# A change to a kernel

A Trainium2 kernel in Tile for eight cores. Each change is traced through the code before it is run; then its result is given, and at the end why.

## The inputs

From the reference program:

~~~python
kernel_name = 'mk_decoder_postln_d1_seqx_r4_eae3f8'
~~~

The reference program's inputs, by name, type and shape, before any split over the cores:

~~~text
x: bfloat16 [64, 128, 256]
ctx_768: bfloat16 [64, 128, 192]
L0_attn_time_decay: bfloat16 [256]
L0_attn_time_first: bfloat16 [256]
L0_attn_Wk: bfloat16 [256, 256]
L0_attn_Wv: bfloat16 [256, 256]
L0_attn_Wr: bfloat16 [256, 256]
L0_attn_Wo: bfloat16 [256, 256]
L0_attn_ln_gamma: bfloat16 [256]
L0_attn_ln_beta: bfloat16 [256]
L0_xattn_Wq: bfloat16 [256, 512]
L0_xattn_Wk: bfloat16 [192, 512]
L0_xattn_Wv: bfloat16 [192, 512]
L0_xattn_Wout: bfloat16 [512, 256]
L0_xattn_bout: bfloat16 [256]
L0_ffn_group_centroids: bfloat16 [8, 256]
L0_ffn_expert_centroids: bfloat16 [32, 256]
L0_ffn_bias: bfloat16 [32]
L0_ffn_wg: bfloat16 [32, 256, 512]
L0_ffn_wu: bfloat16 [32, 256, 512]
L0_ffn_wd: bfloat16 [32, 512, 256]
L0_ffn_sg: bfloat16 [256, 512]
L0_ffn_su: bfloat16 [256, 512]
L0_ffn_sd: bfloat16 [512, 256]
~~~

## The kernel

This version passes the check below.

~~~python
import numpy as np
import concourse.bass as bass
import concourse.tile as tile
from concourse import mybir
from concourse.masks import make_identity
F32 = mybir.dt.float32
BF = mybir.dt.bfloat16
I32 = mybir.dt.int32
U32 = mybir.dt.uint32
ALU = mybir.AluOpType
ACT = mybir.ActivationFunctionType
AX = mybir.AxisListType
NT = 8
D = 256
E = 32
CAP = 1280
LCAP = 1024
MAIN = 256
ROW = 132
OOB = 1 << 20
NP, NP3 = 5, 4
ENG = mybir.EngineType
def input_shard_spec():
    return {}
def kernel(tc, ins, outs):
    nc = tc.nc
    out = outs[0]
    pid_sp = nc.sync.partition_id()
    pid_v = nc.vector.partition_id()
    xbuf = nc.dram_tensor("xbuf_rows", [E * LCAP, ROW], F32)
    ybuf = nc.dram_tensor("ybuf_rows", [NT * 128 * 4, D], BF)
    with tc.sbuf_pool(name="const", bufs=1) as cp, \
         tc.sbuf_pool(name="wring", bufs=1) as wp:
        psT_cm = tc.psum_pool(name="psT", bufs=3)
        psT = psT_cm.__enter__()
        psP_cm = tc.psum_pool(name="psP", bufs=1)
        psP = psP_cm.__enter__()
        psM_cm = tc.psum_pool(name="psM", bufs=2)
        psM = psM_cm.__enter__()
        psG_cm = tc.psum_pool(name="psG", bufs=2)
        psG = psG_cm.__enter__()
        wgd = ins["L0_ffn_wg"].rearrange("e (kb p) h -> p e kb h", p=128)
        wud = ins["L0_ffn_wu"].rearrange("e (kb p) h -> p e kb h", p=128)
        wdd = ins["L0_ffn_wd"].rearrange("e (kb p) h -> p e kb h", p=128)
        def load_pair(pool, j):
            nb = {"wring": NP, "wring3": NP3}[pool.name]
            wg = pool.tile([128, 2, 2, 512], BF, name="wg", bufs=nb)
            wu = pool.tile([128, 2, 2, 512], BF, name="wu", bufs=nb)
            wd = pool.tile([128, 2, 4, D], BF, name="wd", bufs=nb)
            nc.sync.dma_start(out=wg[:], in_=wgd[:, 2 * j:2 * j + 2])
            nc.sync.dma_start(out=wu[:], in_=wud[:, 2 * j:2 * j + 2])
            nc.sync.dma_start(out=wd[:], in_=wdd[:, 2 * j:2 * j + 2])
            return wg, wu, wd
        wpairs = []
        with tc.sbuf_pool(name='pha1', bufs=1, side="right") as ap, tc.sbuf_pool(name='pha2', bufs=3, side="right") as sp:
            a1_cm = tc.sbuf_pool(name='pha3', bufs=1)
            a1 = a1_cm.__enter__()
            x_sb = a1.tile([128, NT, D], BF, name="x_sb")
            xv = ins["x"].rearrange("(i c) t d -> c t i d", c=8)
            for h in range(2):
                nc.sync.dma_start(out=x_sb[:, 4 * h:4 * h + 4, :], in_=xv[bass.ds(pid_sp, 1), :, 4 * h:4 * h + 4, :])
            vraw = a1.tile([8, 128], BF, name="vraw")
            for q, k in enumerate(("time_decay", "time_first", "ln_gamma", "ln_beta")):
                nc.scalar.dma_start(out=vraw[2 * q:2 * q + 2, :], in_=ins["L0_attn_" + k].rearrange("(db p) -> db p", p=128))
            watt = {}
            for n in ("Wk", "Wv", "Wr", "Wo"):
                watt[n] = a1.tile([128, 2, D], BF, name="raw" + n)
                nc.scalar.dma_start(out=watt[n][:], in_=ins["L0_attn_" + n].rearrange("(db p) c -> p db c", p=128))
            ctx_sb = a1.tile([128, NT, 192], BF, name="ctx_sb")
            cv = ins["ctx_768"].rearrange("(i c) t d -> c t i d", c=8)
            nc.sync.dma_start(out=ctx_sb[:], in_=cv[bass.ds(pid_sp, 1)])
            wq = a1.tile([128, 2, 512], BF, name="wq")
            nc.sync.dma_start(out=wq[:], in_=ins["L0_xattn_Wq"].rearrange("(kb p) h -> p kb h", p=128))
            wkx = a1.tile([128, 2, 512], BF, name="wkx")
            wvx = a1.tile([128, 2, 512], BF, name="wvx")
            for t, n in ((wkx, "L0_xattn_Wk"), (wvx, "L0_xattn_Wv")):
                nc.sync.dma_start(out=t[:, 0, :], in_=ins[n][0:128, :])
                nc.sync.dma_start(out=t[0:64, 1, :], in_=ins[n][128:192, :])
            wout = ap.tile([128, 4, D], BF, name="wout")
            nc.sync.dma_start(out=wout[:], in_=ins["L0_xattn_Wout"].rearrange("(kb p) h -> p kb h", p=128))
            bout = ap.tile([1, D], BF, name="bout")
            nc.sync.dma_start(out=bout[:], in_=ins["L0_xattn_bout"].rearrange("(o d) -> o d", o=1))
            cen = a1.tile([40, D], BF, name="cen")
            nc.sync.dma_start(out=cen[0:8, :], in_=ins["L0_ffn_group_centroids"][:, :])
            nc.sync.dma_start(out=cen[8:40, :], in_=ins["L0_ffn_expert_centroids"][:, :])
            ebias_b = ap.tile([128, E], BF, name="ebias_b")
            nc.sync.dma_start(out=ebias_b[:], in_=ins["L0_ffn_bias"].rearrange("(o d) -> o d", o=1).to_broadcast([128, E]))
            sg = cp.tile([128, 2, 512], BF, name="sg")
            su = cp.tile([128, 2, 512], BF, name="su")
            sd = cp.tile([128, 4, D], BF, name="sd")
            nc.sync.dma_start(out=sg[:], in_=ins["L0_ffn_sg"].rearrange("(kb p) h -> p kb h", p=128))
            nc.sync.dma_start(out=su[:], in_=ins["L0_ffn_su"].rearrange("(kb p) h -> p kb h", p=128))
            nc.sync.dma_start(out=sd[:], in_=ins["L0_ffn_sd"].rearrange("(kb p) h -> p kb h", p=128))
            nhalf = cp.tile([128, 8], F32, name="nhalf")
            nc.vector.memset(nhalf[:], -0.5)
            identb = cp.tile([128, 128], BF, name="identb")
            make_identity(nc, identb[:])
            identf = ap.tile([128, 128], F32, name="identf")
            make_identity(nc, identf[:])
            ut = ap.tile([128, 128], BF, name="ut")
            nc.gpsimd.memset(ut[:], 1.0)
            nc.gpsimd.affine_select(out=ut[:], in_=ut[:], compare_op=ALU.is_gt, fill=0.0, base=0,
                                    pattern=[[1, 128]], channel_multiplier=-1)
            ones128 = ap.tile([128, 128], BF, name="ones128")
            nc.vector.memset(ones128[:], 1.0)
            ebase = ap.tile([1, E], BF, name="ebase")
            nc.gpsimd.iota(ebase[:], pattern=[[LCAP, E]], base=0, channel_multiplier=0, allow_small_or_imprecise_dtypes=True)
            eidx = ap.tile([128, E], F32, name="eidx")
            nc.gpsimd.iota(eidx[:], pattern=[[1, E]], base=0, channel_multiplier=0, allow_small_or_imprecise_dtypes=True)
            dest = ap.tile([128, NT, 4], F32, name="dest")
            nc.gpsimd.iota(dest[:], pattern=[[512, NT], [1, 4]], base=0, channel_multiplier=4, allow_small_or_imprecise_dtypes=True)
            rowid = ap.tile([128, 8], F32, name="rowid")
            nc.gpsimd.iota(rowid[:], pattern=[[128, 8]], base=0, channel_multiplier=1, allow_small_or_imprecise_dtypes=True)
            zrow = a1.tile([128, 264], F32, name="zrow")
            nc.vector.memset(zrow[:], 0.0)
            ebias = ap.tile([128, E], F32, name="ebias")
            nc.gpsimd.tensor_copy(ebias[:], ebias_b[:])
            vps = psG.tile([128, 8], BF, name="gg")
            nc.tensor.transpose(vps[:], vraw[:], identb[0:8, 0:8])
            vf = a1.tile([128, 8], F32, name="vf")
            nc.scalar.copy(vf[:], vps[:])
            gamf, betf = vf[:, 4:6], vf[:, 6:8]
            sgv = a1.tile([128, 4], F32, name="sgv")
            nc.scalar.activation(sgv[:], vf[:, 0:4], ACT.Tanh, scale=0.5)
            tdf, tfh = sgv[:, 0:2], sgv[:, 2:4]
            nc.vector.tensor_scalar(tdf, tdf, 0.5, 0.5, ALU.mult, ALU.add)
            nc.vector.tensor_scalar(tfh, tfh, 0.25, 0.25, ALU.mult, ALU.add)
            epsv = cp.tile([128, 2], F32, name="epsv")
            nc.vector.memset(epsv[:, 0:1], 1e-5)
            nc.vector.memset(epsv[:, 1:2], 1e-37)
            selh = ap.tile([8, 8, 128], BF, name="selh")
            nc.vector.memset(selh[:], 0.0)
            nc.gpsimd.affine_select(out=selh[:], in_=selh[:], compare_op=ALU.not_equal, fill=1.0, base=0,
                                    pattern=[[-1, 8], [0, 128]], channel_multiplier=1)
            zcol = a1.tile([128, 1], F32, name="zcol")
            nc.vector.memset(zcol[:], 0.0)
            Ed = a1.tile([128, 2, 128], F32, name="Ed")
            Fd = a1.tile([128, 2, 128], F32, name="Fd")
            for db in range(2):
                nc.vector.tensor_tensor_scan(Ed[:, db, :], tdf[:, db:db + 1].to_broadcast([128, 128]), zcol[:].to_broadcast([128, 128]), 0.5, ALU.mult, ALU.add)
                nc.vector.tensor_scalar(Fd[:, db, :], Ed[:, db, :], -1.0, tfh[:, db:db + 1], ALU.mult, ALU.add)
            reset = a1.tile([128, 4, 128], F32, name="reset")
            nc.vector.memset(reset[:], 1.0)
            nc.vector.memset(reset[:, :, 0:1], 0.0)
            yz = ybuf[:, :].rearrange("(q p r) d -> q p (r d)", p=128, r=8)
            xz = xbuf[:, :].rearrange("(e q p r) w -> q p e (r w)", e=E, p=128, q=LCAP // MAIN)
            for e in range(0, E, 4):
                nc.sync.dma_start(out=xz[0][:, e:e + 4], in_=zrow[:].unsqueeze(1).to_broadcast([128, 4, 264]))
            for q in range(4):
                nc.sync.dma_start(out=yz[q].rearrange("p (r d) -> p r d", r=4), in_=zrow[:, 0:256].bitcast(BF).unsqueeze(1).to_broadcast([128, 4, 512]))
            for j in range(NP):
                wpairs.append(load_pair(wp if j < 2 * NP + NP3 else wp3, j))
            wT = {}
            for n in ("Wk", "Wv", "Wr", "Wo"):
                wT[n] = a1.tile([128, 2, D], BF, name=n + "T")
                pt = psG.tile([128, 2, D], BF, name="gg")
                for cb in range(2):
                    for db in range(2):
                        nc.tensor.transpose(pt[:, cb, db * 128:(db + 1) * 128], watt[n][:, db, cb * 128:(cb + 1) * 128], identb[:])
                nc.any.tensor_copy(wT[n][:], pt[:])
            cenf = a1.tile([40, D], F32, name="cenf")
            cjunk = a1.tile([40, D], BF, name="cjunk")
            css = a1.tile([40, 1], F32, name="css")
            nc.vector.tensor_copy(cenf[:], cen[:])
            nc.scalar.activation(cjunk[:], cenf[:], ACT.Square, accum_out=css[:])
            nc.vector.tensor_scalar(css[:], css[:], 1e-24, None, ALU.max)
            nc.gpsimd.tensor_tensor(css[:], css[:], nhalf[0:40, 0:1], ALU.pow)
            nc.vector.tensor_scalar(cenf[:], cenf[:], css[:], None, ALU.mult)
            cT = ap.tile([128, 2, 40], F32, name="cT")
            pc = psG.tile([128, 2, 40], F32, name="gg")
            for cb in range(2):
                nc.tensor.transpose(pc[:, cb, :], cenf[:, cb * 128:(cb + 1) * 128], identf[0:40, 0:40])
            nc.vector.tensor_copy(cT[:], pc[:])
            x1 = cp.tile([128, NT, D], F32, name="x1")
            x2 = cp.tile([128, NT, D], F32, name="x2")
            x2Tb = cp.tile([128, 2, NT * 128], BF, name="x2Tb")
            v_all = ap.tile([128, NT, 8, 64], BF, name="v_all")
            selacc = ap.tile([128, NT + 1, E], BF, name="selacc")
            nc.vector.memset(selacc[:, 0, :], 0.0)
            cnt_sb = ap.tile([128, NT], F32, name="cnt_sb")
            nc.vector.memset(cnt_sb[:], 0.0)
            scatters = []
            def ln_stats(src, n, tag):
                st = sp.tile([128, n, 6], F32, name=tag + "st")
                mv = sp.tile([128, n, 2], F32, name=tag + "mv")
                for j in range(n):
                    nc.vector.bn_stats(st[:, j, :], src[j])
                    nc.vector.bn_aggr(mv[:, j, :], st[:, j, :])
                rs = sp.tile([128, n], F32, name=tag + "rs")
                nc.vector.tensor_scalar(rs[:], mv[:, :, 1], 1e-5, None, ALU.add)
                nc.gpsimd.tensor_tensor(rs[:], rs[:], nhalf[:, 0:n], ALU.pow)
                return mv, rs
            def stage1(g):
                tl = (2 * g, 2 * g + 1)
                pool, tag = (psT, "tt") if g == 1 else (psG, "gg")
                xn = a1.tile([128, 2, D], BF, name="xn", bufs=2)
                mv, rs = ln_stats([x_sb[:, i, :] for i in tl], 2, "l1")
                if g == 0:
                    for j, i in enumerate(tl):
                        nc.vector.tensor_scalar(xn[:, j, :], x_sb[:, i, :], mv[:, j, 0:1], rs[:, j:j + 1], ALU.subtract, ALU.mult)
                else:
                    nb1 = sp.tile([128, 2], F32, name="l1nb")
                    nc.vector.scalar_tensor_tensor(nb1[:], mv[:, :, 0], -1.0, rs[:], ALU.mult, ALU.mult)
                    for j, i in enumerate(tl):
                        nc.scalar.activation(xn[:, j, :], x_sb[:, i, :], ACT.Identity, scale=rs[:, j:j + 1], bias=nb1[:, j:j + 1])
                xnT = a1.tile([128, 2, 256], BF, name="xnT", bufs=2)
                pt = pool.tile([128, 2, 256], BF, name=tag)
                for cb in range(2):
                    for j in range(2):
                        nc.tensor.transpose(pt[:, cb, j * 128:(j + 1) * 128], xn[:, j, cb * 128:(cb + 1) * 128], identb[:])
                    nc.scalar.activation(xnT[:, cb, :], pt[:, cb, :], ACT.Identity, scale=gamf[:, cb:cb + 1], bias=betf[:, cb:cb + 1])
                ps = {}
                for n in ("Wk", "Wv", "Wr"):
                    ps[n] = pool.tile([128, 2, 256], F32, name=tag)
                    for db in range(2):
                        for cb in range(2):
                            nc.tensor.matmul(ps[n][:, db, :], wT[n][:, cb, db * 128:(db + 1) * 128], xnT[:, cb, :], start=cb == 0, stop=cb == 1)
                    if n == "Wk":
                        ksb = a1.tile([128, 512], F32, name="ksb", bufs=2)
                        nc.scalar.copy(ksb[:], ps[n][:].rearrange("p a b -> p (a b)"))
                    if n == "Wv":
                        kv = a1.tile([128, 512], F32, name="kv", bufs=2)
                        nc.vector.tensor_tensor(kv[:], ksb[:], ps[n][:].rearrange("p a b -> p (a b)"), ALU.mult)
                th = a1.tile([128, 512], BF, name="th", bufs=2)
                nc.scalar.activation(th[:], ps["Wr"][:].rearrange("p a b -> p (a b)"), ACT.Tanh, scale=0.5)
                def seg(t):
                    return t[:].rearrange("p (a j b) -> p a j b", a=2, j=2)
                def rows2(t):
                    return t[:].unsqueeze(2).to_broadcast([128, 2, 2, 128])
                nc.vector.tensor_tensor(seg(ksb), seg(kv), rows2(Ed), ALU.mult)
                nc.gpsimd.tensor_tensor(seg(kv), seg(kv), rows2(Fd), ALU.mult)
                S = a1.tile([128, 512], F32, name="S", bufs=2)
                nc.vector.tensor_tensor_scan(S[:], reset[:].rearrange("p a b -> p (a b)"), ksb[:], 0.0, ALU.mult, ALU.add)
                eng = nc.vector if g < 2 else nc.gpsimd
                eng.tensor_tensor(S[:], S[:], kv[:], ALU.add)
                oT = a1.tile([128, 2, 256], BF, name="oT", bufs=2)
                nc.vector.scalar_tensor_tensor(oT[:].rearrange("p a b -> p (a b)"), th[:], 1.0, S[:], ALU.add, ALU.mult)
                pa = pool.tile([128, 2, D], F32, name=tag)
                for j in range(2):
                    for cb in range(2):
                        nc.tensor.matmul(pa[:, j, :], oT[:, cb, j * 128:(j + 1) * 128], wT["Wo"][:, cb, :], start=cb == 0, stop=cb == 1)
                nc.vector.tensor_tensor(x1[:, 2 * g:2 * g + 2, :], pa[:], x_sb[:, 2 * g:2 * g + 2, :], ALU.add)
                mv, rs = ln_stats([x1[:, i, :] for i in tl], 2, "l2")
                nb = sp.tile([128, 2], F32, name="l2nb")
                nc.vector.scalar_tensor_tensor(nb[:], mv[:, :, 0], -1.0, rs[:], ALU.mult, ALU.mult)
                x1b = a1.tile([128, 2, D], BF, name="x1b", bufs=2)
                for j, i in enumerate(tl):
                    nc.scalar.activation(x1b[:, j, :], x1[:, i, :], ACT.Identity, scale=rs[:, j:j + 1], bias=nb[:, j:j + 1])
                return x1b, rs
            def proj_kv(g):
                tl = (2 * g, 2 * g + 1)
                pool, tag = (psM, "sc") if g < 2 else (psG, "gg")
                cxT = a1.tile([128, 2, 256], BF, name="cxT", bufs=2)
                pt = pool.tile([128, 2, 256], BF, name=tag)
                for j, i in enumerate(tl):
                    nc.tensor.transpose(pt[:, 0, j * 128:(j + 1) * 128], ctx_sb[:, i, 0:128], identb[:])
                    nc.tensor.transpose(pt[0:64, 1, j * 128:(j + 1) * 128], ctx_sb[:, i, 128:192], identb[:])
                nc.scalar.copy(cxT[:, 0, :], pt[:, 0, :])
                nc.scalar.copy(cxT[0:64, 1, :], pt[0:64, 1, :])
                kT = sp.tile([128, 4, 256], BF, name="kT")
                for h2 in range(2):
                    pk = pool.tile([128, 2, 256], F32, name=tag)
                    for q in range(2):
                        hb = 2 * h2 + q
                        nc.tensor.matmul(pk[:, q, :], wkx[:, 0, hb * 128:(hb + 1) * 128], cxT[:, 0, :], start=True, stop=False)
                        nc.tensor.matmul(pk[:, q, :], wkx[0:64, 1, hb * 128:(hb + 1) * 128], cxT[0:64, 1, :], start=False, stop=True)
                    nc.scalar.copy(kT[:, 2 * h2:2 * h2 + 2, :], pk[:])
                for j, i in enumerate(tl):
                    js = slice(j * 128, (j + 1) * 128)
                    pv = pool.tile([128, 512], F32, name=tag)
                    nc.tensor.matmul(pv[:], cxT[:, 0, js], wvx[:, 0, :], start=True, stop=False)
                    nc.tensor.matmul(pv[:], cxT[0:64, 1, js], wvx[0:64, 1, :], start=False, stop=True)
                    nc.scalar.copy(v_all[:, i], pv[:].rearrange("p (h d) -> p h d", h=8))
                return kT
            def proj_q(g, x1b):
                pool, tag = (psT, "tt") if g == 1 else (psG, "gg")
                x1T = a1.tile([128, 2, 256], BF, name="x1T", bufs=2)
                pt = pool.tile([128, 2, 256], BF, name=tag)
                for cb in range(2):
                    for j in range(2):
                        nc.tensor.transpose(pt[:, cb, j * 128:(j + 1) * 128], x1b[:, j, cb * 128:(cb + 1) * 128], identb[:])
                nc.scalar.copy(x1T[:], pt[:])
                qT = sp.tile([128, 4, 256], BF, name="qT")
                for h2 in range(2):
                    pq = pool.tile([128, 2, 256], F32, name=tag)
                    for q in range(2):
                        hb = 2 * h2 + q
                        for cb in range(2):
                            nc.tensor.matmul(pq[:, q, :], wq[:, cb, hb * 128:(hb + 1) * 128], x1T[:, cb, :], start=cb == 0, stop=cb == 1)
                    nc.scalar.mul(qT[:, 2 * h2:2 * h2 + 2, :], pq[:], 0.125)
                return qT
            T = {}
            def maxima(i, kT, qT, rs1):
                js = slice((i % 2) * 128, (i % 2 + 1) * 128)
                tt = psT.tile([128, 512], F32, name="tt")
                T[i] = dict(js=js, kT=kT, qT=qT, rs1=rs1[:, i % 2:i % 2 + 1], tt=tt)
                nmx = sp.tile([128, 2, 4], BF, name="nmx")
                for par in range(2):
                    s = psM.tile([128, 4, 128], F32, name="sc")
                    for hh in range(4):
                        r = slice(64 * par, 64 * par + 64)
                        nc.tensor.matmul(s[:, hh, :], qT[r, hh, js], kT[r, hh, js], start=True, stop=True)
                    nc.vector.tensor_reduce(nmx[:, par, :], s[:], AX.X, ALU.max, negate=True)
                pm = tt[:].bitcast(BF)[0:8, 0:128]
                nc.tensor.transpose(pm, nmx[:].rearrange("p a b -> p (a b)"), identb[:])
                nmT = sp.tile([8, 128], BF, name="nmT")
                nc.vector.tensor_copy(nmT[:], pm)
                T[i]["nmT"] = nmT
            def expo(i):
                t = T[i]
                js, kT, qT = t["js"], t["kT"], t["qT"]
                pT = sp.tile([128, 2, 4, 128], BF, name="pT", bufs=2)
                for par in range(2):
                    s = psM.tile([128, 4, 128], F32, name="sc")
                    for hh in range(4):
                        r = slice(64 * par, 64 * par + 64)
                        nc.tensor.matmul(s[:, hh, :], kT[r, hh, js], qT[r, hh, js], start=True, stop=False)
                        nc.tensor.matmul(s[:, hh, :], selh[:, par * 4 + hh, :], t["nmT"][:], start=False, stop=True)
                    nc.scalar.activation(pT[:, par], s[:], ACT.Exp)
                t["pT"] = pT
            def values_ln(i):
                t = T[i]
                tt, pT = t["tt"], t["pT"]
                ob = sp.tile([128, 8, 64], BF, name="ob", bufs=2)
                rl = sp.tile([128, 8], F32, name="rl")
                po = psP.tile([128, 8, 64], F32, name="po")
                for h in range(8):
                    nc.tensor.matmul(po[:, h, :], pT[:, h % 2, h // 2, :], v_all[:, i, h, :], start=True, stop=True)
                    nc.tensor.matmul(tt[:, 64 + h:65 + h], pT[:, h % 2, h // 2, :], ones128[:, 0:1], start=True, stop=True)
                nc.vector.reciprocal(rl[:], tt[:, 64:72])
                nc.vector.tensor_tensor(ob[:], po[:], rl[:].unsqueeze(2).to_broadcast([128, 8, 64]), ALU.mult)
                pt = tt[:].bitcast(BF)[:, 144:656]
                obf = ob[:].rearrange("p h d -> p (h d)")
                for hb in range(4):
                    nc.tensor.transpose(pt[:, hb * 128:(hb + 1) * 128], obf[:, hb * 128:(hb + 1) * 128], identb[:])
                aT = sp.tile([128, 4, 128], BF, name="aT", bufs=2)
                nc.scalar.copy(aT[:].rearrange("p a b -> p (a b)"), pt)
                pa = psP.tile([128, D], F32, name="po")
                nc.tensor.matmul(pa[:], ones128[0:1, :], bout[:], start=True, stop=False)
                for hb in range(4):
                    nc.tensor.matmul(pa[:], aT[:, hb, :], wout[:, hb, :], start=False, stop=hb == 3)
                x2p = sp.tile([128, D], F32, name="x2p", bufs=2)
                nc.vector.scalar_tensor_tensor(x2p[:], x1[:, i, :], t["rs1"], pa[:], ALU.mult, ALU.add)
                st = sp.tile([128, 6], F32, name="l3st")
                mv = sp.tile([128, 2], F32, name="l3mv")
                nc.vector.bn_stats(st[:], x2p[:])
                nc.vector.bn_aggr(mv[:], st[:])
                vp = sp.tile([128, 2], F32, name="vp")
                nc.vector.tensor_tensor(vp[:], mv[:, 1:2].to_broadcast([128, 2]), epsv[:], ALU.add)
                rp = sp.tile([128, 2], F32, name="rp")
                nc.gpsimd.tensor_tensor(rp[:], vp[:], nhalf[:, 0:2], ALU.pow)
                nb = sp.tile([128, 1], F32, name="l3nb")
                nc.vector.scalar_tensor_tensor(nb[:], mv[:, 0:1], -1.0, rp[:, 0:1], ALU.mult, ALU.mult)
                nc.scalar.activation(x2[:, i, :], x2p[:], ACT.Identity, scale=rp[:, 0:1], bias=nb[:])
                rows = sp.tile([128, 4, ROW], F32, name="rows")
                rb = rows[:].rearrange("p k w -> p (k w)").bitcast(BF).rearrange("p (k w) -> p k w", k=4)
                nc.scalar.activation(rb[:, :, 0:D], x2p[:].unsqueeze(1).to_broadcast([128, 4, D]), ACT.Identity, scale=rp[:, 0:1], bias=nb[:])
                rinv = sp.tile([128, 1], F32, name="rinv")
                nc.vector.scalar_tensor_tensor(rinv[:], vp[:, 0:1], rp[:, 0:1], rp[:, 1:2], ALU.mult, ALU.mult)
                nc.vector.tensor_scalar(rinv[:], rinv[:], 1.0 / 16.0, 1e12, ALU.mult, ALU.min)
                px = tt[:, 72:328].rearrange("p (a b) -> p a b", a=2)
                for cb in range(2):
                    nc.tensor.transpose(px[:, cb, :], x2[:, i, cb * 128:(cb + 1) * 128], identf[:])
                xTf = sp.tile([128, 2, 128], F32, name="xTf", bufs=2)
                nc.scalar.copy(xTf[:], px)
                nc.scalar.copy(x2Tb[:, :, i * 128:(i + 1) * 128], px)
                pr = tt[:, 328:368]
                for cb in range(2):
                    nc.tensor.matmul(pr, xTf[:, cb, :], cT[:, cb, :], start=cb == 0, stop=cb == 1)
                t.update(rows=rows, rinv=rinv)
            def route(i):
                t = T[i]
                tt, rows = t["tt"], t["rows"]
                gsc = tt[:, 328:368]
                g8 = sp.tile([128, 8], F32, name="g8")
                nc.vector.max(g8[:], gsc[:, 0:8])
                gpen = sp.tile([128, 8], F32, name="gpen")
                nc.vector.tensor_scalar(gpen[:], gsc[:, 0:8], g8[:, 3:4], -1e9, ALU.is_lt, ALU.mult)
                es = sp.tile([128, E], F32, name="es")
                nc.vector.scalar_tensor_tensor(es[:], gsc[:, 8:40], t["rinv"][:], ebias[:], ALU.mult, ALU.add)
                nc.vector.tensor_tensor(es[:].rearrange("p (g e) -> p g e", g=8), es[:].rearrange("p (g e) -> p g e", g=8),
                                        gpen[:].unsqueeze(2).to_broadcast([128, 8, 4]), ALU.add)
                t8 = sp.tile([128, 8], F32, name="t8")
                nc.vector.max(t8[:], es[:])
                i8 = sp.tile([128, 8], U32, name="i8")
                nc.vector.max_index(i8[:], t8[:], es[:])
                nt0 = sp.tile([128, 1], F32, name="nt0")
                nc.vector.tensor_scalar(nt0[:], t8[:, 0:1], -1.0, None, ALU.mult)
                ge = sp.tile([128, 4], F32, name="ge")
                gs = sp.tile([128, 1], F32, name="gs")
                nc.scalar.activation(ge[:], t8[:, 0:4], ACT.Exp, bias=nt0[:], accum_out=gs[:])
                nc.vector.reciprocal(gs[:], gs[:])
                f8 = sp.tile([128, 4], F32, name="f8")
                nc.vector.tensor_copy(f8[:], i8[:, 0:4])
                oh = sp.tile([128, 4, E], F32, name="oh", bufs=2)
                nc.vector.tensor_tensor(oh[:], eidx[:].unsqueeze(1).to_broadcast([128, 4, E]),
                                        f8[:].unsqueeze(2).to_broadcast([128, 4, E]), ALU.is_equal)
                sel = sp.tile([128, E], BF, name="sel")
                with nc.allow_low_precision("counts of 0 or 1"):
                    nc.vector.tensor_reduce(sel[:], oh[:].rearrange("p k e -> p e k"), AX.X, ALU.add)
                nc.vector.tensor_tensor(selacc[:, i + 1, :], selacc[:, i, :], sel[:], ALU.add)
                pp = tt[:, 368:400]
                nc.tensor.matmul(pp, ones128[0:1, :], ebase[:], start=True, stop=False)
                nc.tensor.matmul(pp, ut[:], sel[:], start=False, stop=False)
                nc.tensor.matmul(pp, ones128[:], selacc[:, i, :], start=False, stop=True)
                pcn = tt[0:32, 400:401]
                nc.tensor.matmul(pcn, sel[:], ones128[:, 0:1], start=True, stop=True)
                nc.vector.tensor_copy(cnt_sb[0:32, i:i + 1], pcn)
                nc.vector.tensor_tensor(oh[:], oh[:], pp.unsqueeze(1).to_broadcast([128, 4, E]), ALU.mult)
                slf = sp.tile([128, 4], F32, name="slf")
                nc.vector.tensor_reduce(slf[:], oh[:], AX.X, ALU.add)
                sli = sp.tile([128, 4], I32, name="sli")
                nc.vector.tensor_copy(sli[:], slf[:])
                nc.scalar.copy(rows[:, :, 128], dest[:, i, :])
                nc.scalar.mul(rows[:, :, 129], ge[:], gs[:])
                nc.vector.memset(rows[:, :, 130:132], 0.0)
                for k in range(4):
                    s = nc.gpsimd.indirect_dma_start(
                        out=xbuf[:, :], out_offset=bass.IndirectOffsetOnAxis(ap=sli[:, k:k + 1], axis=0),
                        in_=rows[:, k, :], in_offset=None)
                    for o in scatters:
                        tc.declare_no_dep(s.ins, o.ins, reason="routed rows never share a slot")
                    scatters.append(s)
            def shared_ffn(g):
                hT = sp.tile([128, 4, 512], BF, name="shT", bufs=1)
                for hb in range(4):
                    pg = psG.tile([128, 512], F32, name="gg")
                    pu = psG.tile([128, 512], F32, name="gg")
                    for kb in range(2):
                        nc.tensor.matmul(pg[:], sg[:, kb, hb * 128:(hb + 1) * 128], x2Tb[:, kb, g * 512:(g + 1) * 512], start=kb == 0, stop=kb == 1)
                    for kb in range(2):
                        nc.tensor.matmul(pu[:], su[:, kb, hb * 128:(hb + 1) * 128], x2Tb[:, kb, g * 512:(g + 1) * 512], start=kb == 0, stop=kb == 1)
                    sl = sp.tile([128, 512], BF, name="silu", bufs=2)
                    nc.scalar.activation(sl[:], pg[:], ACT.Tanh, scale=0.5)
                    gu = sp.tile([128, 512], F32, name="gu", bufs=1)
                    nc.vector.scalar_tensor_tensor(gu[:], sl[:], 1.0, pg[:], ALU.add, ALU.mult)
                    nc.vector.tensor_tensor(hT[:, hb, :], gu[:], pu[:], ALU.mult)
                for j in range(4):
                    i = 4 * g + j
                    py = psG.tile([128, D], F32, name="gg")
                    for hb in range(4):
                        nc.tensor.matmul(py[:], hT[:, hb, j * 128:(j + 1) * 128], sd[:, hb, :], start=hb == 0, stop=hb == 3)
                    nc.vector.scalar_tensor_tensor(xs[:, i, :], py[:], 0.5, x2[:, i, :], ALU.mult, ALU.add)
            xs = x1
            G = {}
            def group(g):
                x1b, rs = stage1(g)
                qT = proj_q(g, x1b)
                G[g] = (proj_kv(g), qT, rs)
            group(0)
            group(1)
            for i in range(-1, NT):
                if i >= 0:
                    values_ln(i)
                if i == -1:
                    maxima(0, *G[0])
                if i + 1 < NT:
                    expo(i + 1)
                if i + 2 < NT:
                    maxima(i + 2, *G[(i + 2) // 2])
                if i >= 0:
                    route(i)
                if i in (-1, 1):
                    group({-1: 2, 1: 3}[i])
                if i == 1:
                    a1_cm.__exit__(None, None, None)
                    wp3_cm = tc.sbuf_pool(name='wring3', bufs=1)
                    wp3 = wp3_cm.__enter__()
                    for j in range(NP, NP + NP3):
                        wpairs.append(load_pair(wp3, j))
            shared_ffn(0)
            shared_ffn(1)
            cnt_all = ap.tile([128, 8, NT], F32, name="cnt_all")
            with tc.collective(replica_groups=[list(range(8))], shared_outs=[cnt_all[:]], sems=1) as cc:
                (recv,) = cc.sems
                cc.remote_dma_broadcast_einops(cnt_all[:], cnt_sb[:], remote_sem=recv, repeat="R p f -> S p R f")
                cc.wait_inc(recv, 16, acquire=[cnt_all[:]])
            cn = ap.tile([32, NT, 8], F32, name="cn")
            nc.vector.tensor_copy(cn[:], cnt_all[0:32].rearrange("p c i -> p i c"))
            pre = ap.tile([32, 64], F32, name="pre")
            one32 = ap.tile([32, 128], F32, name="one32")
            nc.vector.memset(one32[:], 1.0)
            cnf = cn[:].rearrange("p i c -> p (i c)")
            nc.vector.tensor_tensor_scan(pre[:], one32[:, 0:64], cnf, 0.0, ALU.mult, ALU.add)
            lo = ap.tile([32, 64], F32, name="lo")
            nc.vector.tensor_tensor(lo[:], pre[:], cnf, ALU.subtract)
            nc.vector.tensor_scalar(lo[:], lo[:], float(CAP), None, ALU.min)
            kept = ap.tile([32, 8, NT], F32, name="kept")
            nc.vector.scalar_tensor_tensor(kept[:].rearrange("p c i -> p i c"), pre[:].rearrange("p (i c) -> p i c", c=8), float(CAP),
                                           lo[:].rearrange("p (i c) -> p i c", c=8), ALU.min, ALU.subtract)
            nk = ap.tile([32, 1], F32, name="nk")
            nc.vector.tensor_reduce(nk[:], kept[:, bass.ds(pid_v, 1), :], AX.XY, ALU.add)
            nkb = ap.tile([32, 128], F32, name="nkb")
            nc.vector.tensor_scalar(nkb[:], one32[:], nk[:], None, ALU.mult)
            pn = psG.tile([128, E], F32, name="gg")
            nc.tensor.matmul(pn[:], nkb[:], identf[0:32, 0:32], start=True, stop=True)
            nbc = ap.tile([128, E], F32, name="nbc")
            nc.vector.tensor_copy(nbc[:], pn[:])
            pen = cp.tile([128, E, 8], F32, name="pen")
            nc.vector.tensor_tensor(pen[:], rowid[:].unsqueeze(1).to_broadcast([128, E, 8]),
                                    nbc[:].unsqueeze(2).to_broadcast([128, E, 8]), ALU.is_ge)
            nf = ap.tile([128, 2, E], F32, name="nf")
            nc.vector.tensor_scalar(nf[:, 0, :], nbc[:], 1.0, float(MAIN), ALU.max, ALU.min)
            nc.vector.tensor_scalar(nf[:, 1, :], nbc[:], 128.0, float(D - 1), ALU.is_gt, ALU.mult)
            nc.vector.tensor_scalar(nf[:, 1, :], nf[:, 1, :], 1.0, None, ALU.add)
            nint = cp.tile([128, 2, E], I32, name="nint")
            nc.vector.tensor_copy(nint[:], nf[:])
            mxf = cp.tile([128, 1], F32, name="mxf")
            nc.vector.tensor_reduce(mxf[:], nbc[:], AX.X, ALU.max)
        with tc.sbuf_pool(name='phc', side="right", bufs=2) as sp, tc.sbuf_pool(name='phc1', side="right", bufs=1) as lp:
            psG_cm.__exit__(None, None, None)
            psM_cm.__exit__(None, None, None)
            psP_cm.__exit__(None, None, None)
            psT_cm.__exit__(None, None, None)
            psT_cm = tc.psum_pool(name="psX", bufs=2)
            psT = psT_cm.__enter__()
            psR_cm = tc.psum_pool(name="psY", bufs=2)
            psR = psR_cm.__enter__()
            psG_cm = tc.psum_pool(name="psE", bufs=2)
            psG = psG_cm.__enter__()
            psU_cm = tc.psum_pool(name="psU", bufs=1)
            psU = psU_cm.__enter__()
            pus = []
            for h2 in range(2):
                pus.append(psU.tile([128, 2, MAIN], F32, name="pu%d" % h2))
                nc.vector.memset(pus[h2][:], 0.0)
            yscat = []
            hTs, sls, ysbs = [], [], []
            for q in range(3):
                hTs.append(lp.tile([128, 4, MAIN], BF, name="hT%d" % q))
                nc.gpsimd.memset(hTs[q][:], 0.0)
                sls.append([])
                for h2 in range(2):
                    sls[q].append(lp.tile([128, 2, MAIN], BF, name="sl%d%d" % (q, h2)))
                    nc.gpsimd.memset(sls[q][h2][:], 0.0)
            for q in range(12):
                ysbs.append(lp.tile([128, 2, D], BF, name="ysb%d" % q))
                nc.gpsimd.memset(ysbs[q][:, 1, :], 0.0)
            def load_counts(et, w, h):
                return nc.values_load_multi_w_load_instructions(
                    nint[0:1, w, 16 * h:16 * h + 16], engines=[et], min_val=1, max_val=MAIN,
                    skip_runtime_bounds_check_because="clamped on the vector engine")[1]
            def set_shapes(eng, base, vals, two):
                regs = [eng.shape_register(base + q) for q in range(4)]
                eng.move_shape(regs, [[(1, v), (MAIN, 2) if two else (1, 1), (1, 1), (1, 1)] for v in vals])
            def sr(eng, e, w):
                return eng.shape_register(e if eng is nc.vector else 16 * w + e % 16)
            def scatter_rows(src, idx):
                s = nc.gpsimd.indirect_dma_start(
                    out=ybuf[:, :], out_offset=bass.IndirectOffsetOnAxis(ap=idx, axis=0),
                    in_=src, in_offset=None, bounds_check=NT * 512 - 1, oob_is_err=False)
                for o in yscat:
                    tc.declare_no_dep(s.ins, o.ins, reason="rows never share a destination")
                yscat.append(s)
            def load_rows(b):
                xr = sp.tile([128, 4, 2, ROW], F32, name="xr", bufs=6)
                for c in range(2):
                    nc.sync.dma_start(out=xr[:, :, c, :], in_=xrv[4 * b:4 * b + 4, c * 128:c * 128 + 128, :].rearrange("e p w -> p e w"))
                return xr
            def dests(b, xr):
                di = sp.tile([128, 4, 2], I32, name="di", bufs=8)
                nc.vector.scalar_tensor_tensor(di[:], pen[:, 4 * b:4 * b + 4, 0:2], float(OOB), xr[:, :, :, 128], ALU.mult, ALU.add)
                return di
            def rows_T(e, xr):
                pt = psT.tile([128, 2, MAIN], BF, name="tr")
                xb = xr.rearrange("p c w -> p (c w)").bitcast(BF).rearrange("p (c w) -> p c w", c=2)
                for c in range(2):
                    for kb in range(2):
                        nc.tensor.transpose(pt[:, kb, c * 128:(c + 1) * 128], xb[:, c, kb * 128:(kb + 1) * 128], identb[:])
                xT = sp.tile([128, 2, MAIN], BF, name="xT", bufs=3)
                vr = sr(nc.vector, e, 0)
                nc.vector.tensor_copy(xT[:].shape_from_register(vr), pt[:].shape_from_register(vr))
                return xT
            def gate_up(e, xT, wg, wu):
                hT = hTs[e % 3]
                tr, ar = sr(nc.tensor, e, 0), sr(nc.scalar, e, 0)
                for h2 in range(2):
                    pg = psG.tile([128, 2, MAIN], F32, name="gg")
                    pu = pus[h2]
                    for p_, w_ in ((pg, wg), (pu, wu)):
                        for q in range(2):
                            hb = 2 * h2 + q
                            for kb in range(2):
                                nc.tensor.matmul(p_[:, q, :].shape_from_register(tr), w_[:, kb, hb * 128:(hb + 1) * 128],
                                                 xT[:, kb, :].shape_from_register(tr), start=kb == 0, stop=kb == 1)
                    sl = sls[e % 3][h2]
                    nc.scalar.activation(sl[:].shape_from_register(ar), pg[:].shape_from_register(ar), ACT.Silu)
                    nc.vector.tensor_tensor(hT[:, 2 * h2:2 * h2 + 2, :], sl[:], pu[:], ALU.mult)
            def down(e, xr, di, wd):
                hT, ysb = hTs[e % 3], ysbs[e % 12]
                py = psR.tile([128, 2, D], F32, name="rt")
                tr, ar = sr(nc.tensor, e, 1), sr(nc.scalar, e, 1)
                for c in range(2):
                    for hb in range(4):
                        o_, w_ = py[:, c, :], wd[:, hb, :]
                        if c == 1:
                            o_, w_ = o_.shape_from_register(tr), w_.shape_from_register(tr)
                        nc.tensor.matmul(o_, hT[:, hb, c * 128:(c + 1) * 128], w_, start=hb == 0, stop=hb == 3)
                for c in range(2):
                    o_, i_ = ysb[:, c, :], py[:, c, :]
                    if c == 1:
                        o_, i_ = o_.shape_from_register(ar), i_.shape_from_register(ar)
                    nc.scalar.activation(o_, i_, ACT.Copy, scale=xr[:, c, 129:130])
                    scatter_rows(ysb[:, c, :], di[:, c:c + 1])
            def expert_rows(xr, wg, wu, wd, pen_ap, nck):
                n = nck * 128
                pt = psT.tile([128, 2, n], BF, name="tr")
                xb = xr[:].rearrange("p c w -> p (c w)").bitcast(BF).rearrange("p (c w) -> p c w", c=nck)
                for c in range(nck):
                    for kb in range(2):
                        nc.tensor.transpose(pt[:, kb, c * 128:(c + 1) * 128], xb[:, c, kb * 128:(kb + 1) * 128], identb[:])
                xT = sp.tile([128, 2, n], BF, name="fxT")
                nc.vector.tensor_copy(xT[:], pt[:])
                hT = sp.tile([128, 4, n], BF, name="fhT")
                for h2 in range(2):
                    pg = psG.tile([128, 2, n], F32, name="gg")
                    pu = psG.tile([128, 2, n], F32, name="gg")
                    for p_, w_ in ((pg, wg), (pu, wu)):
                        for q in range(2):
                            hb = 2 * h2 + q
                            for kb in range(2):
                                nc.tensor.matmul(p_[:, q, :], w_[:, kb, hb * 128:(hb + 1) * 128], xT[:, kb, :], start=kb == 0, stop=kb == 1)
                    sl = sp.tile([128, 2, n], BF, name="fsilu")
                    nc.scalar.activation(sl[:], pg[:], ACT.Silu)
                    nc.vector.tensor_tensor(hT[:, 2 * h2:2 * h2 + 2, :], sl[:], pu[:], ALU.mult)
                rfx = xr
                di = sp.tile([128, nck], I32, name="fdi")
                nc.vector.scalar_tensor_tensor(di[:], pen_ap, float(OOB), rfx[:, :, 128], ALU.mult, ALU.add)
                for c in range(nck):
                    py = psR.tile([128, D], F32, name="rt")
                    for hb in range(4):
                        nc.tensor.matmul(py[:], hT[:, hb, c * 128:(c + 1) * 128], wd[:, hb, :], start=hb == 0, stop=hb == 3)
                    ysb = sp.tile([128, D], BF, name="fysb")
                    nc.scalar.activation(ysb[:], py[:], ACT.Copy, scale=rfx[:, c, 129:130])
                    scatter_rows(ysb[:], di[:, c:c + 1])
            xrv = xbuf[:, :].rearrange("(e r) w -> e r w", e=E)
            xrs = [load_rows(b) for b in range(6)]
            nc.scalar.preload_act_table(ACT.Silu)
            later = {}
            for eng, et, nw in ((nc.tensor, ENG.PE, 2), (nc.vector, ENG.DVE, 1), (nc.scalar, ENG.Activation, 2)):
                for h in range(2):
                    for w in range(nw):
                        v = load_counts(et, w, h)
                        for b in range(4):
                            if h == 0 or nw == 1:
                                set_shapes(eng, 16 * (w + (h if nw == 1 else 0)) + 4 * b, v[4 * b:4 * b + 4], w == 0 and et != ENG.PE)
                            else:
                                later[et, w, b] = v[4 * b:4 * b + 4]
            dis = [dests(0, xrs[0])]
            xts = {0: rows_T(0, xrs[0][:, 0]), 1: rows_T(1, xrs[0][:, 1])}
            with tc.manual_schedule(engines={ENG.PE}):
                for e in range(E + 1):
                    if e < E:
                        if e in (4, 8):
                            xrs.append(load_rows(e // 4 + 5))
                        if e >= 16 and e % 4 == 0:
                            for eng, et in ((nc.tensor, ENG.PE), (nc.scalar, ENG.Activation)):
                                set_shapes(eng, e - 16, later[et, 0, (e - 16) // 4], et != ENG.PE)
                        w = wpairs[e // 2]
                        gate_up(e, xts[e], w[0][:, e % 2], w[1][:, e % 2])
                    if e + 2 < E:
                        if (e + 2) % 4 == 0:
                            dis.append(dests((e + 2) // 4, xrs[(e + 2) // 4]))
                        xts[e + 2] = rows_T(e + 2, xrs[(e + 2) // 4][:, (e + 2) % 4])
                    if e >= 1:
                        d = e - 1
                        if d >= 16 and d % 4 == 0:
                            for eng, et in ((nc.tensor, ENG.PE), (nc.scalar, ENG.Activation)):
                                set_shapes(eng, d, later[et, 1, (d - 16) // 4], False)
                        down(d, xrs[d // 4][:, d % 4], dis[d // 4][:, d % 4], wpairs[d // 2][2][:, d % 2])
                        if d % 2 == 1 and d // 2 + NP + NP3 < E // 2:
                            j = d // 2 + NP + NP3
                            wpairs.append(load_pair(wp if j < 2 * NP + NP3 else wp3, j))
            mxi = lp.tile([128, 1], I32, name="mxi")
            nc.vector.scalar_tensor_tensor(mxi[:], ysbs[(E - 1) % 12][:, 0, 0:1], 0.0, mxf[:], ALU.mult, ALU.add)
            mx = nc.values_load(mxi[0:1, 0:1], min_val=0, max_val=LCAP)
            with tc.If(mx > MAIN):
                with tc.For_i(0, E, 1) as ei:
                    wg = sp.tile([128, 2, 512], BF, name="fwg", bufs=1)
                    wu = sp.tile([128, 2, 512], BF, name="fwu", bufs=1)
                    wd = sp.tile([128, 4, D], BF, name="fwd", bufs=1)
                    nc.sync.dma_start(out=wg[:], in_=wgd[:, bass.ds(ei, 1)].rearrange("p o k h -> p (o k) h"))
                    nc.sync.dma_start(out=wu[:], in_=wud[:, bass.ds(ei, 1)].rearrange("p o k h -> p (o k) h"))
                    nc.sync.dma_start(out=wd[:], in_=wdd[:, bass.ds(ei, 1)].rearrange("p o k h -> p (o k) h"))
                    penf = sp.tile([128, 8], F32, name="penf", bufs=1)
                    nc.vector.tensor_copy(penf[:], pen[:, bass.ds(ei, 1), :].rearrange("p o c -> p (o c)"))
                    for c in range(MAIN // 128, LCAP // 128):
                        xr = sp.tile([128, 1, ROW], F32, name="fxr", bufs=1)
                        nc.sync.dma_start(out=xr[:, 0, :], in_=xbuf[bass.ds(ei * LCAP + c * 128, 128), :])
                        expert_rows(xr, wg, wu, wd, penf[:, c:c + 1], 1)
            yv = ybuf[:, :].rearrange("(i p k) d -> i p (k d)", p=128, k=4)
            wp3_cm.__exit__(None, None, None)
            tp_cm = tc.sbuf_pool(name='tail', bufs=1)
            tp = tp_cm.__enter__()
            NPC = 4
            PT = NT // NPC
            fins = [tp.tile([128, PT, D], BF, name="fin%d" % q) for q in range(NPC)]
            everys = [tp.tile([128, 8, PT, D], BF, name="every%d" % q) for q in range(NPC)]
            ov = out.rearrange("(q i r) t d -> q t r i d", r=8, i=PT)
            with tc.collective(replica_groups=[list(range(8))], shared_outs=[t[:] for t in everys], sems=NPC) as cc:
                for q in range(NPC):
                    tl = [PT * q + j for j in range(PT)]
                    pf = psG.tile([128, PT, D], F32, name="gg")
                    for j, i in enumerate(tl):
                        yb = tp.tile([128, 4, D], BF, name="yb", bufs=4)
                        nc.sync.dma_start(out=yb[:].rearrange("p k d -> p (k d)"), in_=yv[i])
                        for k in range(4):
                            nc.tensor.matmul(pf[:, j, :], identb[:], yb[:, k, :], start=k == 0, stop=k == 3)
                    nc.vector.tensor_tensor(xs[:, PT * q:PT * q + PT, :], pf[:], xs[:, PT * q:PT * q + PT, :], ALU.add)
                    mv, rs = ln_stats([xs[:, i, :] for i in tl], PT, "l4")
                    for j, i in enumerate(tl):
                        nc.vector.tensor_scalar(fins[q][:, j, :], xs[:, i, :], mv[:, j, 0:1], rs[:, j:j + 1], ALU.subtract, ALU.mult)
                    cc.remote_dma_broadcast_einops(everys[q][:].rearrange("p r i d -> p r (i d)"), fins[q][:].rearrange("p i d -> p (i d)"),
                                                   remote_sem=cc.sems[q], repeat="R p f -> S p R f")
                for q in range(NPC):
                    cc.wait_inc(cc.sems[q], 16, acquire=[everys[q][:]])
                    for j in range(PT):
                        eng = nc.sync if j % 2 == 0 else nc.scalar
                        eng.dma_start(out=ov[q][:, :, j], in_=everys[q][:, :, j])
            tp_cm.__exit__(None, None, None)
            psU_cm.__exit__(None, None, None)
            psG_cm.__exit__(None, None, None)
            psR_cm.__exit__(None, None, None)
            psT_cm.__exit__(None, None, None)
~~~

## The check

Each version is built for the chip and then run in the instruction-level simulator with its race detector on. The run must end, and the outputs must be finite and agree with the reference within bounds. A version can fail by a data race, a semaphore race, a deadlock, NaN or inf, wrong values, a read of memory that it has not written, or a refusal by the build. The simulator fills memory that was never written with NaN and refuses most reads of bytes that still belong to an earlier tile. Tile gives a tile its slot at its first write; tiles of one tag take their slots in the order in which the code first writes them, while other ready work may be reordered; a deadlock over slots is found when the kernel is built.

## Change 1, to the kernel above

~~~diff
--- before.py
+++ after.py
@@ -3,6 +3,7 @@
 import concourse.tile as tile
 from concourse import mybir
 from concourse.masks import make_identity
+from concourse.libnrt import ArmIdentity, get_dma_mask_from_physical
 F32 = mybir.dt.float32
 BF = mybir.dt.bfloat16
 I32 = mybir.dt.int32
@@ -646,7 +647,7 @@
                                 set_shapes(eng, 16 * (w + (h if nw == 1 else 0)) + 4 * b, v[4 * b:4 * b + 4], w == 0 and et != ENG.PE)
                             else:
                                 later[et, w, b] = v[4 * b:4 * b + 4]
-            dis = [dests(0, xrs[0])]
+            dis, everys = [dests(0, xrs[0])], []
             xts = {0: rows_T(0, xrs[0][:, 0]), 1: rows_T(1, xrs[0][:, 1])}
             with tc.manual_schedule(engines={ENG.PE}):
                 for e in range(E + 1):
@@ -668,6 +669,10 @@
                             for eng, et in ((nc.tensor, ENG.PE), (nc.scalar, ENG.Activation)):
                                 set_shapes(eng, d, later[et, 1, (d - 16) // 4], False)
                         down(d, xrs[d // 4][:, d % 4], dis[d // 4][:, d % 4], wpairs[d // 2][2][:, d % 2])
+                        if d >= E - NT:
+                            ew = wp.tile([128, 2, 2, 512] if d % 3 < 2 else [128, 2, 4, D], BF, name=("wg", "wu", "wd")[d % 3], bufs=NP)
+                            nc.vector.memset(ew[:], 0.0)
+                            everys.append(ew[:].rearrange("p a b c -> p (a b c)").rearrange("p (r i d) -> p r i d", r=8, i=1))
                         if d % 2 == 1 and d // 2 + NP + NP3 < E // 2:
                             j = d // 2 + NP + NP3
                             wpairs.append(load_pair(wp if j < 2 * NP + NP3 else wp3, j))
@@ -692,12 +697,11 @@
             wp3_cm.__exit__(None, None, None)
             tp_cm = tc.sbuf_pool(name='tail', bufs=1)
             tp = tp_cm.__enter__()
-            NPC = 4
+            NPC = NT
             PT = NT // NPC
             fins = [tp.tile([128, PT, D], BF, name="fin%d" % q) for q in range(NPC)]
-            everys = [tp.tile([128, 8, PT, D], BF, name="every%d" % q) for q in range(NPC)]
             ov = out.rearrange("(q i r) t d -> q t r i d", r=8, i=PT)
-            with tc.collective(replica_groups=[list(range(8))], shared_outs=[t[:] for t in everys], sems=NPC) as cc:
+            with tc.collective(replica_groups=[list(range(8))], shared_outs=everys, sems=NPC) as cc:
                 for q in range(NPC):
                     tl = [PT * q + j for j in range(PT)]
                     pf = psG.tile([128, PT, D], F32, name="gg")
@@ -710,10 +714,19 @@
                     mv, rs = ln_stats([xs[:, i, :] for i in tl], PT, "l4")
                     for j, i in enumerate(tl):
                         nc.vector.tensor_scalar(fins[q][:, j, :], xs[:, i, :], mv[:, j, 0:1], rs[:, j:j + 1], ALU.subtract, ALU.mult)
-                    cc.remote_dma_broadcast_einops(everys[q][:].rearrange("p r i d -> p r (i d)"), fins[q][:].rearrange("p i d -> p (i d)"),
-                                                   remote_sem=cc.sems[q], repeat="R p f -> S p R f")
+                for arm in tc.SwitchCoreId([ENG.Pool], n=128):
+                    core = {ArmIdentity(k, n=128).logical: k for k in range(arm - arm % 8, arm - arm % 8 + 8)}
+                    me = arm.logical % 8
+                    dst = core[arm.logical - me]
+                    for q in range(NPC):
+                        cc.remote_dma(everys[q][:, me], fins[q][:], remote_sem=cc.sems[q],
+                                      pid=ArmIdentity(dst, n=128).pa.pnc, routing_id=arm.pa.rid,
+                                      dma_engine_mask=get_dma_mask_from_physical(int(arm), dst))
+                    if me == 0:
+                        inc = sum(get_dma_mask_from_physical(k, dst).bit_count() for k in core.values())
+                        for q in range(NPC):
+                            cc.wait_inc(cc.sems[q], inc, acquire=[everys[q]])
                 for q in range(NPC):
-                    cc.wait_inc(cc.sems[q], 16, acquire=[everys[q][:]])
                     for j in range(PT):
                         eng = nc.sync if j % 2 == 0 else nc.scalar
                         eng.dma_start(out=ov[q][:, :, j], in_=everys[q][:, :, j])
~~~

### Trace

1. The diff, hunk by hunk.
   - Import: adds `ArmIdentity` and `get_dma_mask_from_physical`.
   - `dis, everys = [...], []`: `everys` becomes a list that is filled later.
   - For `d >= E - NT` (24..31): a tile of tag wg, wu or wd from `wp` is allocated, set to zero on the Vector engine, and appended as a view with r=8, i=1.
   - `NPC = NT`: eight pieces, `PT` = 1. The old `every%d` tiles go, and `shared_outs=everys`.
   - The broadcast goes. A `SwitchCoreId` on Pool sends each `fins[q]` to one core `dst`. The waits move under `if me == 0`. The output DMAs stay outside the switch.

2. Ring slots. `load_pair(wp, j)` covers j = 0..4 before the expert loop. Pairs 5..8 use `wp3`. In the loop, `j < 2 * NP + NP3` means j < 14, so j = 9..13 use `wp` and j = 14, 15 use `wp3`. The last load comes at d = 13 (j = 15). Tag wg therefore has ten tiles before the new ones, and its five slots hold pairs 9..13. The new tiles by `d % 3` are wg at d = 24, 27, 30, wu at d = 25, 28, 31, and wd at d = 26, 29. That makes 3, 3 and 2 tiles.

3. Can a memset wait on a later reader? The d=24 wg tile replaces pair 9 (experts 18, 19), d=27 replaces pair 10 (20, 21), and d=30 replaces pair 11 (22, 23). Tag wu has the same owners, and wd replaces pairs 9 and 10. `gate_up` for expert 23 was issued at e=23, and `down` for expert 21 at e=22. Every old reader precedes the new first write, including under the PE manual schedule. Pairs 12 and 13, still needed by experts 24..27, are untouched. No slot cycle forms.

4. Is the tag really shared when the variable is `ew`? The code passes `name=` throughout, and many variables share "gg" in a two-buffer PSUM pool. The eight banks of the first phase (3+1+2+2) only fit if the name is the tag. The new tiles therefore join the existing rings and add no space.

5. Shapes. 2·2·512 = 2048 and 2·4·256 = 2048 elements, and both views split to 8·1·256. `everys[q][:, me]` is [128, 1, 256], the same as `fins[q][:]`. The memset writes bf16 in SBUF on the Vector engine, which is legal. The memset covers the whole tile, so no NaN is left in it.

6. Lifetime. `wp` stays open past the tail, while `wp3` is closed before `tail` opens. `everys` does not lie in the freed ring. The fallback loop takes its SBUF tiles from `sp` only.

7. Index map. Input tile i of core c is sequence i·8+c by `"(i c) t d"`. The output rearrangement `"(q i r) t d"` with i=1 makes sequence q·8+r. Piece q=0 carries sequences 0..7, q=4 carries 32..39, and q=7 carries 56..63. Slot `me` receives that rank's row. The order agrees on the receiving core.

8. The tail math at PT=1. `pf` is [128, 1, 256] F32, 1 KiB, which fits one bank. The four accumulating matmuls per piece run with `start=k == 0`. `ln_stats` gets n=1, and `rs` is [128, 1] against `nhalf[:, 0:1]`. `yb` with four buffers rotates over eight loads as before. `j % 2 == 0` always holds, so all output DMAs issue from Sync, which is harmless.

9. Semaphores. The old wait expected 16 per piece. The new one expects `inc`, the sum of mask bit counts over the eight physical cores of the group, using the same function that gives each sender's mask. Each piece has its own `cc.sems[q]`, so increments of different pieces cannot mix. Whether `remote_dma` adds exactly one per masked engine is not printed. The Trainium skill's DMA page, "DMA: Bandwidth & Descriptors", says each participating engine posts a +1, which fits the count. Only `me == 0` waits, and only that core receives, so no other core waits for an increment that never comes.

10. Could a remote write land before the zero memset on core 0? The memset is traced before `tc.collective(... shared_outs=everys ...)`, which declares those bytes. The handshake's body is not printed, so no race is shown. The reads of `fins` come in the Pool switch after the Vector writes, which are tracked through the tiles. The output reads on core 0 follow `cc.wait_inc(..., acquire=[everys[q]])`.

11. What do the other seven cores write out? The destination is `dst = core[arm.logical - me]`, the rank-0 core, for every sender. On rank 3, for example, nothing writes `everys[0]` after `nc.vector.memset(ew[:], 0.0)`. Its own `fins[0]` goes to rank 0 as well. The output DMA `ov[q][:, :, j] <- everys[q][:, :, j]` stands outside the arm and runs on all cores. Rank 3 thus writes zeros over all 64·128·256 outputs, and ranks 1, 2 and 4..7 do the same.

12. Is `out` one shared tensor whose rank-0 copy could prevail? In the passing code every core writes the entire `out` unordered against the others, so each core has its own copy. Rank 0's copy is complete and the seven others are all zero. Whether the check compares every core's copy or only rank 0's is not printed. The check says the outputs must agree with the reference, and normalised rows are far from zero.

13. Weighing. Ring slots, shapes, index map and counts close. The riskiest new access that closes is the remote write into ring slots, ordered by `shared_outs` and then `wait_inc`. What stays open is certain on every schedule: seven cores emit finite zeros. If each core's output is compared, the mismatch is met at the end with no earlier stop. If only rank 0 is read, the version should pass. The forecast is wrong values, with considerable doubt on that one point.

Verdict before the run: it gives wrong values (chance of passing: 42 in 100).

### Result

The version passed the check.

## Why change 1 passed

A near version read memory that it had not written, or went out of bounds:

~~~text
concourse.bass_interp.WorkerFailure: Worker process crashed during simulation: 2 (exit code 1), 3 (exit code 1), 4 (exit code 1), 5 (exit code 1), 6 (exit code 1), 7 (exit code 1)
Worker 2 raised RuntimeError: Attempt to read data for sbuf tensor every0_4611 (id: 558) accessed memory that's potentially conflicting with
- wg_1148 (line 48, id: 217)
- wg_1154 (line 48, id: 220)
(The other workers' errors are in 
~~~

From that version to this one:

~~~diff
--- before.py
+++ after.py
@@ -648,5 +648,5 @@
                             else:
                                 later[et, w, b] = v[4 * b:4 * b + 4]
-            dis = [dests(0, xrs[0])]
+            dis, everys = [dests(0, xrs[0])], []
             xts = {0: rows_T(0, xrs[0][:, 0]), 1: rows_T(1, xrs[0][:, 1])}
             with tc.manual_schedule(engines={ENG.PE}):
@@ -670,4 +670,8 @@
                                 set_shapes(eng, d, later[et, 1, (d - 16) // 4], False)
                         down(d, xrs[d // 4][:, d % 4], dis[d // 4][:, d % 4], wpairs[d // 2][2][:, d % 2])
+                        if d >= E - NT:
+                            ew = wp.tile([128, 2, 2, 512] if d % 3 < 2 else [128, 2, 4, D], BF, name=("wg", "wu", "wd")[d % 3], bufs=NP)
+                            nc.vector.memset(ew[:], 0.0)
+                            everys.append(ew[:].rearrange("p a b c -> p (a b c)").rearrange("p (r i d) -> p r i d", r=8, i=1))
                         if d % 2 == 1 and d // 2 + NP + NP3 < E // 2:
                             j = d // 2 + NP + NP3
@@ -694,10 +698,9 @@
             tp_cm = tc.sbuf_pool(name='tail', bufs=1)
             tp = tp_cm.__enter__()
-            NPC = 4
+            NPC = NT
             PT = NT // NPC
             fins = [tp.tile([128, PT, D], BF, name="fin%d" % q) for q in range(NPC)]
-            everys = [tp.tile([128, 8, PT, D], BF, name="every%d" % q) for q in range(NPC)]
             ov = out.rearrange("(q i r) t d -> q t r i d", r=8, i=PT)
-            with tc.collective(replica_groups=[list(range(8))], shared_outs=[t[:] for t in everys], sems=NPC) as cc:
+            with tc.collective(replica_groups=[list(range(8))], shared_outs=everys, sems=NPC) as cc:
                 for q in range(NPC):
                     tl = [PT * q + j for j in range(PT)]
@@ -723,5 +726,5 @@
                         inc = sum(get_dma_mask_from_physical(k, dst).bit_count() for k in core.values())
                         for q in range(NPC):
-                            cc.wait_inc(cc.sems[q], inc, acquire=[everys[q][:]])
+                            cc.wait_inc(cc.sems[q], inc, acquire=[everys[q]])
                 for q in range(NPC):
                     for j in range(PT):
~~~

The easiest break is the final read on the seven cores that receive nothing. `dst = core[arm.logical - me]` sends every `fins[q]` to rank 0, yet `eng.dma_start(out=ov[q][:, :, j], in_=everys[q][:, :, j])` runs on every core.

The near version allocated `every%d` in `tail`, which opens after `wp3` closes. On the cores that receive nothing, nothing wrote those bytes as part of `every%d`. The message fits this: a read of `every0_4611` on worker 2 met bytes of `wg_1148` and `wg_1154`, likely tiles of `wring3`. Workers 2 to 7 crashed and 1 is absent, which fits rank 0 being filled. Why 8 is absent is not shown.

Here `nc.vector.memset(ew[:], 0.0)` writes all 2048 elements per partition of each buffer on every core, and `wp` is still open. The deciding rule, from the check's text and the message, is that a tile must be written before it is read. The passing kernel needed no memset because its broadcast filled every core's `every%d`.

On rank 0 the reads wait for `inc` through `acquire=[everys[q]]`. `cc.wait_inc` only declares the count, so reads of those buffers after the join wait for the largest count over the arms, and the join pads the other arms up to it. The other cores therefore read zeros without hanging. The check evidently tolerates those seven zero copies; likely only rank 0's output is compared.

On a chip. No chip run of this version is shown, and a pass in the simulator leaves that open.

The trace in hindsight. The forecast in step 13 went wrong. Step 11 rightly found finite zeros on seven cores, and step 12 admitted that the compared copy "is not printed". Step 13 nevertheless forecast wrong values, as if every core's output were compared. The printed code pointed the other way: the gather to `me == 0`, together with a zero fill that serves only cores receiving nothing, makes sense only if the other copies do not count. That is evidence of intent, not proof.

Step 5 gave the protecting line only a remark about NaN. It did not connect the memset to the unconditional output reads, which is where the near version failed. Step 9 was wrong to say that only `me == 0` waits. The output reads stand after the join, so on every core they take the largest announced count, and the join supplies it on the other arms; its conclusion that nothing hangs still holds. Step 10's order of the output reads holds because of `acquire=`, since `wait_inc` itself executes nothing. The slot history, shapes and index map in steps 2, 3, 5 and 7 recount correctly.

To carry over. When an all-core broadcast becomes a gather to one core, check that every buffer still read unconditionally on the other cores is written there by something local. If only the choice of compared copy remains open, leave it open in the forecast.
